# A change to a kernel

A Trainium2 kernel in raw Bass. Each change is traced through the code before it is run; then its result is given, and at the end why.

## The kernel

This version passes the check below. Parts that the changes do not touch are left out, as marked.

~~~python
from contextlib import ExitStack
import concourse.bass as bass
from concourse import mybir
F32 = mybir.dt.float32
F32R = mybir.dt.float32r
I32 = mybir.dt.int32
U32 = mybir.dt.uint32
ALU = mybir.AluOpType
ACT = mybir.ActivationFunctionType
P = 128
EPS = 1e-5
M_START = -1e38
def tower(nc, x, table, ln1_w, ln1_b, ln2_w, ln2_b, decay, first, Wk, Wv, Wr, Wo, Wkf, Wvf, Wrf,
          w_in, b_in, w_out, out):
    B, T = x.shape
    VOCAB, C = table.shape
    HID = Wkf.shape[0]
    NT = T // P
    NH = HID // P
    CB = C - P
    PAIRS = B // 2
    assert T == 512 and P < C <= P + 64 and CB == 64 and HID % P == 0 and B % 2 == 0
    QKV = 5
    H0_SLOTS = 3
    steps = range(-2, PAIRS + 1)
    def has(p):
        return 0 <= p < PAIRS
    CHUNKS = {"qkv": QKV, "mix": NH + 2, "ffn": NH}
    norms = []
    for s in steps:
        for kind, p in (("qkv", s + 1), ("mix", s - 1), ("ffn", s - 1)):
# ... lines 32 to 42 left out
    token_outs = [("attn", 0, 0)]
    for p in range(PAIRS):
        token_outs += [("attn", p, 1), ("chan", p, 0), ("chan", p, 1), ("ffn", p, 0)]
        if has(p + 1):
            token_outs.append(("attn", p + 1, 0))
# ... lines 48 to 54 stand in the diff
        def sem(name):
            return ctx.enter_context(nc.semaphore(name))
        ident = sb("ident", [P, P])
        vec_rows = sb("vec_rows", [5 + NH, C])
        vec_cols = sb("vec_cols", [P, 2, 5])
        b_in_col = sb("b_in_col", [P, NH])
        wu = sb("wu", [P, 2, 2])
        bias_qkv = sb("bias_qkv", [P, QKV])
        bias_half = sb("bias_half", [P, QKV])
        bias_kf = sb("bias_kf", [P, NH])
        minus_half = sb("minus_half", [P, 2 * NT])
        qkv_w = sb("qkv_w", [P, 4, QKV * P], F32R)
        kf_w = sb("kf_w", [P, 4, HID], F32R)
        in_w = sb("in_w", [P, 4, HID], F32R)
        rf_w = sb("rf_w", [P, 4, C], F32R)
# ... lines 70 to 79 left out
        h0 = sb("h0", [P, H0_SLOTS, 2, NT, C])
        resid = sb("resid", [P, 2, NT, C])
# ... lines 82 to 104 left out
        def stage(m, c):
            at = taken[0]
            taken[0] += m * c
            return spare[:, at:at + m * c].rearrange("p (m c) -> p m c", c=c)
        nat_qkv = stage(QKV, C)
# ... lines 110 to 121 left out
        ps_t = ctx.enter_context(nc.psum_tensor("ps_t", [P, 2, T], F32))
        ps_c = ctx.enter_context(nc.psum_tensor("ps_c", [P, 4, T], F32))
# ... lines 124 to 127 left out
        lnb_in = sem("lnb_in")
        nat_qkv_in = sem("nat_qkv_in")
        nat_wo_in = sem("nat_wo_in")
        nat_rf_in = sem("nat_rf_in")
        nat_kf_in = sem("nat_kf_in")
# ... lines 133 to 138 stand in the diff
        h0_cleared = sem("h0_cleared")
        rows_ready = sem("rows_ready")
        edges_ready = sem("edges_ready")
        prep_filled = sem("prep_filled")
        prep_high = sem("prep_high")
        prep_low = sem("prep_low")
# ... lines 145 to 172 left out
        z_ready = sem("z_ready")
        act_step = sem("act_step")
# ... lines 175 to 177 left out
        prep = []
        for m in range(0, QKV, 2):
            prep.append(("split", qkv_w, nat_qkv, m, [P] * min(2, QKV - m), 0))
        prep.append(("wo", None, nat_wo, 0, [P, CB], None))
        prep.append(("rf", rf_w, nat_rf, 0, [P, CB], 1))
        for m in range(0, NH, 2):
            prep.append(("split", kf_w, nat_kf, m, [P, P], 1))
        for m in range(0, NH, 2):
            prep.append(("vf", None, nat_vf, m, [P, P], None))
        for m in range(0, NH, 2):
            prep.append(("split", in_w, nat_in, m, [P, P], None))
        SPLIT_W = {id(qkv_w): nat_qkv_in, id(kf_w): nat_kf_in, id(in_w): nat_in_in}
        PREPS = len(prep) + 2
        def prep_bank(n):
# ... lines 192 to 198 stand in the diff
            sp.dma_start(ids[:], x.rearrange("b (p j) -> p b j", j=NT)).then_inc(ids_in, 16)
            for n, v in enumerate((ln1_w, ln2_w, decay, first, ln2_b)):
                sp.dma_start(vec_rows[n:n + 1, :], v.rearrange("(a c) -> a c", a=1)).then_inc(vecs_in, 16)
            sp.dma_start(vec_rows[5:5 + NH, 0:P], b_in.rearrange("(a c) -> a c", c=P)).then_inc(vecs_in, 16)
            for m, w in enumerate((Wk, Wv, Wr)):
                sp.dma_start(nat_qkv[:, m, :], w[0:P, :]).then_inc(nat_qkv_in, 16)
            for m, half, w in ((3, 0, Wk), (3, 1, Wv), (4, 0, Wr), (4, 1, Wr)):
                sp.dma_start(nat_qkv[64 * half:64 * half + 64, m, :], w[P:C, :]).then_inc(nat_qkv_in, 16)
            sp.dma_start(ln1b_all, ln1_b.partition_broadcast(P)).then_inc(lnb_in, 16)
            sp.dma_start(ln2b_all, ln2_b.partition_broadcast(P)).then_inc(lnb_in, 16)
            for w, nat, s in ((Wo, nat_wo, nat_wo_in), (Wrf, nat_rf, nat_rf_in)):
                sp.dma_start(nat[:, 0, :], w[0:P, :]).then_inc(s, 16)
                sp.dma_start(nat[0:CB, 1, :], w[P:C, :]).then_inc(s, 16)
            sp.dma_start(nat_kf, Wkf.rearrange("(m p) c -> p m c", p=P)).then_inc(nat_kf_in, 16)
            sp.dma_start(nat_vf[:, 0, :], Wvf[0:P, :]).then_inc(nat_vf_in, 16)
# ... lines 214 to 219 stand in the diff
                    sp.dma_start(out[2 * p + q].rearrange("(p j) c -> p (j c)", j=NT),
                                 resid[:, q].rearrange("p j c -> p (j c)")).then_inc(out_stored[q], 16)
            for q in range(2):
                sp.wait_ge(out_stored[q], 16 * PAIRS)
        @block.gpsimd
        def _(pool):
# ... lines 226 to 231 left out
            def clear_rows(p):
                if p >= H0_SLOTS:
                    pool.wait_ge(res_ready, 2 * (p - H0_SLOTS) + 2)
                g.memset(h0[:, p % H0_SLOTS], 0.0).then_inc(h0_cleared, 1)
            def gather(p, q):
                b = 2 * p + q
                pool.wait_ge(h0_cleared, p + 1)
                if b == 0:
                    pool.wait_ge(rows_ready, 1)
                for j in range(NT):
                    g.indirect_dma_start(
                        out=h0[:, p % H0_SLOTS, q, j, :], out_offset=None, in_=table,
                        in_offset=bass.IndirectOffsetOnAxis(ap=rows[:, b * NT + j:b * NT + j + 1], axis=0),
                        bounds_check=VOCAB - 1, oob_is_err=False).then_inc(gathered[b], 16)
            def inv_sqrt(kind, p, q):
                e = norm_no[kind, p, q]
                k = 2 if kind == "qkv" else 1
                if e == 0:
                    pool.wait_ge(consts, 2)
                pool.wait_ge(var_ready, e + 1)
                g.tensor_tensor(rstd[:, e, 0:k, :].rearrange("p k j -> p (k j)"),
                                var_arg[:, e, 0:k, :].rearrange("p k j -> p (k j)"),
                                minus_half[:, 0:k * NT], ALU.pow).then_inc(rstd_ready, 1)
            def first_residual(p, q):
                e = norm_no["qkv", p, q]
# ... lines 257 to 259 left out
                for j in range(NT):
                    ins = g.tensor_scalar(resid[:, q, j, :], h0[:, p % H0_SLOTS, q, j, :],
                                          rstd[:, e, 0, j:j + 1], shift[:, e, 0, j:j + 1], ALU.mult, ALU.add)
                ins.then_inc(x0_ready, 1)
            def second_residual(p, q):
                pool.wait_ge(normed_ready, norm_no["mix", p, q] + 1)
                r = resid[:, q].rearrange("p j c -> p (j c)")
                g.tensor_tensor(r, r, h0[:, p % H0_SLOTS, q].rearrange("p j c -> p (j c)"),
                                ALU.add).then_inc(res_ready, 1)
            def weigh_values(p, j):
                t = tile_no(p, j)
                pool.wait_ge(e_ready, 2 * t + 2)
                if t:
                    pool.wait_ge(st_ready, 4 * t)
                v = val[:, p % 2, j, :].unsqueeze(1).to_broadcast([P, 2, T])
                g.tensor_tensor(ev[:], ex[:, 2:4, :], v, ALU.mult).then_inc(ev_ready, 1)
            def weigh_centre(p, j):
                t = tile_no(p, j)
                pool.wait_ge(w_ready, 2 * t + 2)
                g.tensor_tensor(cen[:, 0, :], cen[:, 1, :], val[:, p % 2, j, :],
                                ALU.mult).then_inc(ecv_ready, 1)
            def weigh_states(p, j, *parts):
                t = tile_no(p, j)
                for n in parts or (0, 1):
                    pool.wait_ge(st_ready, 4 * t + 2 * n + 2)
                    s = st[:, 2 * n:2 * n + 2, :]
                    g.tensor_tensor(s, s, wt[:, t % 2], ALU.mult).then_inc(sw_ready, 1)
            def square(p, q):
                n = chunk_start("mix", p, q)
                for m in range(0, NH, 2):
                    pool.wait_ge(c_freed, n + m + 1)
                    h = hid[:, q, m, :]
                    g.tensor_tensor(h, h, h, ALU.mult).then_inc(even_ready, 1)
            clear_rows(0)
            gather(0, 0)
# ... lines 295 to 325 stand in the diff
                    weigh_values(wkv, 1)
                if has(nxt) and nxt >= H0_SLOTS:
                    clear_rows(nxt)
                if has(mix):
                    inv_sqrt("ffn", mix, 0)
                if has(wkv):
                    weigh_centre(wkv, 1)
                    weigh_states(wkv, 1)
                if has(nxt) and nxt >= H0_SLOTS:
                    gather(nxt, 0)
                if has(mix):
                    inv_sqrt("ffn", mix, 1)
                if has(nxt):
                    if nxt >= H0_SLOTS:
                        gather(nxt, 1)
                    inv_sqrt("qkv", nxt, 0)
                    inv_sqrt("qkv", nxt, 1)
                if has(wkv):
                    first_residual(wkv, 0)
                    inv_sqrt("mix", wkv, 0)
        @block.scalar
        def _(act):
            a = nc.scalar
            own = [0]
            def after(ins):
                own[0] += 1
                ins.then_inc(act_step, 1)
                act.wait_ge(act_step, own[0])
            def prepare(first_item, last_item):
                for n, (kind, dst, nat, m, sizes, ln) in list(enumerate(prep))[first_item:last_item]:
                    bank = prep_bank(n)
# ... lines 357 to 359 left out
                    cols = sum(sizes)
                    if kind == "split" or kind == "rf":
                        if kind == "rf":
                            a.activation(nat_rf_t[:, 0, :], bank[:, 0:C], ACT.Identity).then_inc(act_step, 1)
                            a.activation(nat_rf_t[:, 1, :], bank[:, 256:256 + C], ACT.Identity).then_inc(act_step, 1)
                            own[0] += 2
                        at = m * P
                        sa = 1.0 if ln is None else vec_cols[:, 0, ln:ln + 1]
# ... lines 368 to 377 stand in the diff
                        own[0] += 1
                        act.wait_ge(edges_ready, 3)
                        a.activation(wo_b[0:64, 0, :], bank[64:128, 256:256 + C], ACT.Identity, scale=0.5)\
                            .then_inc(act_step, 1)
                        own[0] += 1
                        a.activation(wo_b[64:128, 1, :], bank[64:128, 256:256 + C], ACT.Identity, scale=0.5)\
                            .then_inc(prep_high, 1)
                    else:
                        a.activation(vf_w[:, m:m + 2, :], bank[:, 0:2 * C].rearrange("p (m c) -> p m c", c=C),
                                     ACT.Identity, scale=0.5).then_inc(prep_high, 1)
            def round_high(kind, p, q):
                e = norm_no[kind, p, q]
                act.wait_ge(t_filled, e + 1)
                if e >= 2:
                    act.wait_ge(c_filled, chunks_to[e - 2])
                a.activation(act_a[:, e % 2, 0, :], ps_t[:, 0], ACT.Identity).then_inc(high_ready, 1)
                a.activation(act_b[64:128, e % 2, :], ps_t[64:128, 1], ACT.Identity).then_inc(high_ready, 1)
# ... lines 395 to 401 stand in the diff
                    act.wait_ge(bias_ready, 1)
                a.activation(key[:, slot, q, :], bank[0], ACT.Identity, bias=bias_qkv[:, 0:1]).then_inc(c_freed, 1)
                act.wait_ge(c_filled, n + 2)
                a.activation(val[:, slot, q, :], bank[1], ACT.Identity, bias=bias_qkv[:, 1:2]).then_inc(c_freed, 1)
                act.wait_ge(c_filled, n + 3)
                a.activation(rec[:, slot, q, :], bank[2], ACT.Tanh, bias=bias_half[:, 2:3], scale=0.5)\
                    .then_inc(c_freed, 1)
                act.wait_ge(c_filled, n + 4)
                mine = slice(64 * q, 64 * q + 64)
                own[0] += 1
                a.activation(key[mine, slot, 2, :], bank[3][0:64], ACT.Identity, bias=bias_qkv[0:64, 3:4])\
                    .then_inc(act_step, 1)
                a.activation(val[mine, slot, 2, :], bank[3][64:128], ACT.Identity, bias=bias_qkv[64:128, 3:4])\
                    .then_inc(c_freed, 1)
                act.wait_ge(c_filled, n + 5)
                a.activation(rec[mine, slot, 2, :], bank[4][mine], ACT.Tanh, bias=bias_half[mine, 4:5], scale=0.5)\
                    .then_inc(c_freed, 1)
            def exp_steps(p, j):
                t, part = tile_no(p, j), j // 2
                act.wait_ge(d_ready, 2 * t + 1)
                a.activation(ex[:, 0:2, :], ex[:, 0:2, :], ACT.Exp, bias=wu[:, part, 0:1]).then_inc(e_ready, 1)
                act.wait_ge(d_ready, 2 * t + 2)
                a.activation(ex[:, 2:4, :], ex[:, 2:4, :], ACT.Exp).then_inc(e_ready, 1)
            def exp_weights(p, j):
                t, part = tile_no(p, j), j // 2
                act.wait_ge(w_arg, 2 * t + 1)
                a.activation(wt[:, t % 2], wt[:, t % 2], ACT.Exp).then_inc(w_ready, 1)
                act.wait_ge(w_arg, 2 * t + 2)
                a.activation(cen[:, 1, :], cen[:, 1, :], ACT.Exp, bias=wu[:, part, 1:2])\
                    .then_inc(w_ready, 1)
            def invert(p, j):
                t = tile_no(p, j)
                act.wait_ge(sum_ready, t + 1)
                d = wt[:, t % 2, 1, :]
                after(a.activation(d, d, ACT.Ln))
                a.activation(d, d, ACT.Exp, scale=-1.0).then_inc(rden_ready, 1)
# ... lines 438 to 445 left out
            def take_gate(p, q, h):
# ... lines 447 to 450 left out
                a.activation(gate[:, q, 2 * h:2 * h + 2, :].rearrange("p j c -> p (j c)"),
                             ps_c[:, (n + NH + h) % RING, 0:2 * C], ACT.Tanh, scale=0.5).then_inc(c_freed, 1)
            def take_ffn(p, q):
                n = chunk_start("ffn", p, q)
                act.wait_ge(o_filled, out_no["chan", p, q] + 2)
                for m in range(NH):
                    act.wait_ge(c_filled, n + m + 1)
                    a.activation(hid[:, q, m, :], ps_c[:, (n + m) % RING], ACT.Gelu, bias=b_in_col[:, m:m + 1])\
# ... lines 459 to 482 stand in the diff
                    own[0] += 1
                    a.activation(rf_bias_h[32:33, :].bitcast(F32R), bank[32:33, 0:C], ACT.Identity)\
                        .then_inc(prep_high, 1)
                if has(mix) and has(prj):
# ... lines 487 to 502 stand in the diff
                    exp_steps(wkv, 1)
                if has(mix):
# ... lines 505 to 511 stand in the diff
                    take_ffn(mix, 0)
                if has(wkv):
                    invert(wkv, 1)
                if has(mix):
                    round_high("ffn", mix, 1)
                    take_ffn(mix, 1)
                if has(nxt):
                    round_high("qkv", nxt, 0)
        @block.vector
        def _(dve):
            v = nc.vector
            own = [0]
            def step(ins):
                own[0] += 1
                ins.then_inc(dve_step, 1)
                return own[0]
            def after(ins):
                dve.wait_ge(dve_step, step(ins))
            def set_up():
# ... lines 531 to 537 left out
                bank = ps_c[:, 0]
                v.tensor_copy(vec_cols[:, 0, :], bank[:, 0:5]).then_inc(cols_ready, 1)
                v.tensor_copy(vec_cols[64:128, 1, :], bank[64:128, 16:21]).then_inc(cols_ready, 1)
                v.tensor_copy(vec_cols[0:64, 1, :], bank[64:128, 16:21]).then_inc(cols_ready, 1)
                v.tensor_copy(b_in_col[:], bank[:, 5:5 + NH]).then_inc(cols_ready, 1)
# ... lines 543 to 558 left out
            def prepare(first_item, last_item):
                for n, (kind, dst, nat, m, sizes, ln) in list(enumerate(prep))[first_item:last_item]:
                    bank = prep_bank(n)
                    if kind not in ("split", "rf"):
                        continue
                    dve.wait_ge(prep_high, n + 1)
                    cols, at = sum(sizes), m * P
                    sa = 1.0 if ln is None else vec_cols[:, 0, ln:ln + 1]
# ... lines 567 to 574 stand in the diff
                        if half:
                            step(ins)
                    ins.then_inc(prep_low, 1)
            def statistics(kind, p, q, src):
                e = norm_no[kind, p, q]
# ... lines 580 to 586 left out
                if kind == "qkv":
                    step(v.tensor_scalar(var_arg[:, e, 1, :], var, 1.0 + EPS, EPS * EPS, ALU.mult, ALU.add))
                v.tensor_scalar(var_arg[:, e, 0, :], var, EPS, None, ALU.add).then_inc(var_ready, 1)
            def normalise(kind, p, q, src):
                e = norm_no[kind, p, q]
                k = 2 if kind == "qkv" else 1
# ... lines 593 to 599 left out
                for j in range(NT):
                    ins = v.tensor_scalar(normed[:, e % 2, j, :], src[:, j, :], rstd[:, e, k - 1, j:j + 1],
                                          shift[:, e, k - 1, j:j + 1], ALU.mult, ALU.add)
                    if j < NT - 1:
                        step(ins)
                ins.then_inc(normed_ready, 1)
            def embed_statistics(p, q):
                dve.wait_ge(gathered[2 * p + q], 16 * NT)
                statistics("qkv", p, q, h0[:, p % H0_SLOTS, q])
            def embed_normalise(p, q):
                normalise("qkv", p, q, h0[:, p % H0_SLOTS, q])
            def split_low(kind, p, q):
                e = norm_no[kind, p, q]
                dve.wait_ge(high_ready, 2 * e + 1)
                v.tensor_tensor(act_a[:, e % 2, 1, :], ps_t[:, 0], act_a[:, e % 2, 0, :].bitcast(F32),
                                ALU.subtract).then_inc(low_ready, 1)
                dve.wait_ge(high_ready, 2 * e + 2)
                v.tensor_tensor(act_b[0:64, e % 2, :], ps_t[64:128, 1], act_b[64:128, e % 2, :].bitcast(F32),
                                ALU.subtract).then_inc(low_ready, 1)
# ... lines 619 to 621 left out
            def maxima(p, j):
                t, part, k = tile_no(p, j), j // 2, key[:, p % 2, j, :]
                w = wu[:, part, 0:1].to_broadcast([P, T])
                dve.wait_ge(c_freed, chunk_end("qkv", p, 1 if j else 0))
                if t:
                    dve.wait_ge(w_arg, 2 * t - 1)
                step(v.tensor_tensor_scan(mx[:, 1:T + 1], w, k, M_START, ALU.add, ALU.max))
                done = step(v.tensor_tensor_scan(bass.AP(mx, 2 * T, [[2 * (T + 1), P], [-1, T]]),
                                                 w, bass.AP(key, ((p % 2) * 3 + j) * T + T - 1, [[6 * T, P], [-1, T]]),
                                                 M_START, ALU.add, ALU.max))
                dve.wait_ge(dve_step, done)
                v.tensor_tensor(ex[:, 0:2, :], mx_excl, mx_incl, ALU.subtract).then_inc(d_ready, 1)
                v.tensor_tensor(ex[:, 2:4, :], k.unsqueeze(1).to_broadcast([P, 2, T]), mx_incl, ALU.subtract)\
                    .then_inc(d_ready, 1)
            def common_max(p, j):
                t, part, k = tile_no(p, j), j // 2, key[:, p % 2, j, :]
                m = cen[:, 0, :]
                if t:
                    dve.wait_ge(sum_ready, t)
                if t >= 2:
                    dve.wait_ge(z_ready, t - 1)
                after(v.tensor_tensor(m, mx[:, 0:T], mx_b[:, 1:T + 1], ALU.max))
                after(v.scalar_tensor_tensor(m, k, wu[:, part, 1:2], m, ALU.add, ALU.max))
                v.tensor_tensor(wt[:, t % 2], mx_excl, m.unsqueeze(1).to_broadcast([P, 2, T]), ALU.subtract)\
                    .then_inc(w_arg, 1)
                v.tensor_tensor(cen[:, 1, :], k, m, ALU.subtract).then_inc(w_arg, 1)
            def back(tile, offset, count):
                return bass.AP(tile[:].tensor, offset, [[tile[:].ap[0][0], P], [-1, count]])
            def scans(p, j):
                t = tile_no(p, j)
                for n, (data, base) in enumerate(((ev, 0), (ex, 2 * T))):
                    if n == 0:
                        dve.wait_ge(ev_ready, t + 1)
                    src = ev[:, 0, :] if n == 0 else ex[:, 2, :]
                    v.tensor_tensor_scan(st[:, 2 * n, 1:T], ex[:, 0, 0:T - 1], src[:, 0:T - 1], 0.0,
                                         ALU.mult, ALU.add).then_inc(st_ready, 1)
                    v.tensor_tensor_scan(back(st, (2 * n + 1) * T + T - 2, T - 1),
                                         back(ex, T + T - 1, T - 1), back(data, base + T + T - 1, T - 1), 0.0,
                                         ALU.mult, ALU.add).then_inc(st_ready, 1)
            def sums(p, j):
                t = tile_no(p, j)
                dve.wait_ge(sw_ready, 2 * t + 2)
                dve.wait_ge(ecv_ready, t + 1)
                s = st[:].rearrange("p (n d) t -> p n d t", d=2)
                after(v.tensor_tensor(wt[:, t % 2], s[:, :, 0, :], s[:, :, 1, :], ALU.add))
                v.tensor_tensor(wt[:, t % 2], wt[:, t % 2], cen[:], ALU.add).then_inc(sum_ready, 1)
            def gated(p, j):
                t = tile_no(p, j)
                dve.wait_ge(rden_ready, t + 1)
                y, r = wt[:, t % 2, 0, :], rec[:, p % 2, j, :]
                after(v.tensor_tensor(y, y, wt[:, t % 2, 1, :], ALU.mult))
                if p:
                    dve.wait_ge(o_filled, out_no["attn", p - 1, min(j, 1)] + 2)
                v.scalar_tensor_tensor(mixed[:, j, :], r, 1.0, y, ALU.add, ALU.mult).then_inc(z_ready, 1)
            def add_attention(p, q):
                n = out_no["attn", p, q]
                dve.wait_ge(x0_ready, 2 * p + q + 1)
                for h in range(2):
                    dve.wait_ge(o_filled, n + h + 1)
                    r = resid[:, q, 2 * h:2 * h + 2, :].rearrange("p j c -> p (j c)")
                    v.tensor_tensor(r, ps_o[:, h, 0:2 * C], r, ALU.add).then_inc(o_freed, 1)
                dve.wait_ge(o_freed, n + 2)
                statistics("mix", p, q, resid[:, q])
            def square(p, q):
                n = chunk_start("mix", p, q)
                for m in range(1, NH, 2):
                    dve.wait_ge(c_freed, n + m + 1)
                    h = hid[:, q, m, :]
                    v.tensor_tensor(h, h, h, ALU.mult).then_inc(odd_ready, 1)
            def add_channel_mix(p, q):
# ... lines 692 to 699 left out
                r = resid[:, q].rearrange("p j c -> p (j c)")
                v.tensor_tensor(r, r, gate[:, q].rearrange("p j c -> p (j c)"), ALU.add).then_inc(h1_ready, 1)
                dve.wait_ge(h1_ready, 2 * p + q + 1)
                statistics("ffn", p, q, resid[:, q])
            def add_ffn(p, q):
                n = out_no["ffn", p, q]
                for h in range(2):
                    dve.wait_ge(o_filled, n + h + 1)
                    r = resid[:, q, 2 * h:2 * h + 2, :].rearrange("p j c -> p (j c)")
                    v.tensor_tensor(r, ps_o[:, h, 0:2 * C], r, ALU.add).then_inc(o_freed, 1)
            def fold_channel_biases():
                dve.wait_ge(nat_kf_in, 16)
                for m in range(NH):
                    fold_bias(bias_kf, nat_kf, ln2b_all, m)
                step(v.tensor_copy(ln2b_rep[:, 0, :], vec_cols[:, 0, 4:5].to_broadcast([P, P])))
                step(v.memset(ln2b_rep[0:64, 1, :], 0.0))
                v.tensor_copy(ln2b_rep[64:128, 1, :], vec_cols[64:128, 1, 4:5].to_broadcast([64, P]))\
                    .then_inc(bias_ready, 1)
            set_up()
            set_edges()
            embed_statistics(0, 0)
            prepare(0, 1)
            embed_normalise(0, 0)
            prepare(1, 3)
            embed_statistics(0, 1)
            split_low("qkv", 0, 0)
            dve.wait_ge(lnb_in, 32)
            dve.wait_ge(nat_qkv_in, 16 * 7)
            for m in range(QKV):
# ... lines 729 to 777 stand in the diff
                    scans(wkv, 1)
# ... lines 779 to 785 stand in the diff
                if has(wkv):
                    sums(wkv, 1)
                if has(mix):
                    normalise("ffn", mix, 1, resid[:, 1])
                if has(nxt):
                    embed_statistics(nxt, 0)
                    embed_statistics(nxt, 1)
                if has(mix):
                    split_low("ffn", mix, 1)
# ... lines 795 to 802 stand in the diff
                    add_ffn(mix, 0)
                if has(wkv):
                    add_attention(wkv, 0)
                if has(nxt):
                    split_low("qkv", nxt, 0)
# ... lines 808 to 810 left out
        def _(pe):
            mm = nc.tensor.matmul
            def turn(dst, src, rows_in):
                return nc.tensor.transpose(dst, src, ident[0:rows_in, 0:rows_in])
            def prepare(first_item, last_item):
                for n, (kind, dst, nat, m, sizes, ln) in list(enumerate(prep))[first_item:last_item]:
                    bank = prep_bank(n)
                    if kind == "split":
                        sem_in = SPLIT_W[id(dst)]
# ... lines 820 to 822 left out
                    if n >= 5:
                        pe.wait_ge(prep_high, n - 1)
                        pe.wait_ge(prep_low, splits(n - 1))
                    at = 0
                    if kind == "vf":
                        for i in range(2):
                            c = slice((m + i) * P, (m + i + 1) * P)
                            turn(bank[:, i * C:i * C + P], nat[:, 0, c], P)
                            ins = turn(bank[:, i * C + P:i * C + C], nat[0:CB, 1, c], CB)
                    else:
                        for i, size in enumerate(sizes):
                            turn(bank[:, at:at + size], nat[0:size, m + i, 0:P], size)
                            ins = turn(bank[:, 256 + at:256 + at + size], nat[0:size, m + i, C - P:C], size)
                            at += size
                    ins.then_inc(prep_filled, 1)
            def transposes(kind, p, q):
                e = norm_no[kind, p, q]
                pe.wait_ge(normed_ready, e + 1)
                if e:
                    pe.wait_ge(low_ready, 2 * e)
                for j in range(NT):
                    cols = slice(j, T, NT) if kind == "qkv" else slice(j * P, (j + 1) * P)
                    turn(ps_t[:, 0, cols], normed[:, e % 2, j, 0:P], P)
                    ins = turn(ps_t[:, 1, cols], normed[:, e % 2, j, C - P:C], P)
                ins.then_inc(t_filled, 1)
            def project(kind, p, q, w, chunks):
# ... lines 849 to 852 left out
                for m in range(chunks):
                    if n + m >= RING:
                        pe.wait_ge(c_freed, n + m + 1 - RING)
                    o, c = ps_c[:, (n + m) % RING], slice(m * P, (m + 1) * P)
# ... lines 857 to 861 left out
            def gate_rows(p, q, halves=(0, 1)):
                e = norm_no["mix", p, q]
                n = chunk_start("mix", p, q) + NH
                for h in halves:
                    pe.wait_ge(c_freed, n + h + 1 - RING)
                    for i in range(2):
                        tok = slice((2 * h + i) * P, (2 * h + i + 1) * P)
                        o = ps_c[:, (n + h) % RING, i * C:(i + 1) * C]
                        high, low, b = act_a[:, e % 2, 0, tok], act_a[:, e % 2, 1, tok], act_b[:, e % 2, tok]
                        mm(o, high, rf_w[:, 0, :], start=True, stop=False)
                        mm(o, high, rf_w[:, 1, :], start=False, stop=False)
                        mm(o, low, rf_w[:, 0, :], start=False, stop=False)
                        mm(o, b, rf_w[:, 2, :], start=False, stop=False)
                        mm(o, b, rf_w[:, 3, :], start=False, stop=False)
                        ins = mm(o, rf_pick[:], rf_bias[:], start=False, stop=True)
# ... lines 877 to 883 stand in the diff
                    for i in range(2):
                        o, tok = ps_o[:, h, i * C:(i + 1) * C], slice(2 * h + i, T, NT)
                        mm(o, mixed[:, q, tok], wo_a[:], start=True, stop=False)
                        ins = mm(o, mixed[:, 2, tok], wo_b[:, q, :], start=False, stop=True)
                    ins.then_inc(o_filled, 1)
            def hidden_out(kind, p, q, w, tiles, chunk_ready):
                n = out_no[kind, p, q]
                for j in tiles:
# ... lines 892 to 895 left out
                    for m in range(NH):
                        if j == 0:
                            pe.wait_ge(*chunk_ready(m))
                        ins = mm(o, hid[:, q, m, j * P:(j + 1) * P], w[:, m, :],
                                 start=(m == 0), stop=(m == NH - 1))
                    if i == 1:
                        ins.then_inc(o_filled, 1)
# ... lines 903 to 906 left out
                hidden_out("ffn", p, q, out_w, range(NT),
                           lambda m: (c_freed, chunk_start("ffn", p, q) + m + 1))
            pe.wait_ge(consts, 1)
            pe.wait_ge(vecs_in, 16 * 6)
            turn(ps_c[:, 0, 0:5 + NH], vec_rows[:, 0:P], 5 + NH)
# ... lines 912 to 938 stand in the diff
                    o = prep_bank(len(prep))[:, 0:C]
                    mm(o, ln2b_rep[:, 0, :], nat_rf_t[:, 0, :], start=True, stop=False)
                    mm(o, ln2b_rep[:, 1, :], nat_rf_t[:, 1, :], start=False, stop=True).then_inc(prep_filled, 1)
                    pe.wait_ge(prep_low, splits(len(prep)) + 1)
# ... lines 943 to 948 stand in the diff
                if has(mix) and not has(prj):
                    transposes("mix", mix, 1)
                if has(mix):
                    project("mix", mix, 1, kf_w, NH)
                    channel_out(mix, 0)
                    gate_rows(mix, 1)
# ... lines 955 to 960 stand in the diff
                    project("ffn", mix, 1, in_w, NH)
                if has(wkv):
                    attention_out(wkv, 0)
                if has(nxt):
                    transposes("qkv", nxt, 0)
# ... lines 966 to 987 left out
~~~

## The check

Each version is built for the chip and then run in the instruction-level simulator with its race detector on. The run must end, and the outputs must be finite and agree with the reference within bounds. A version can fail by a data race, a semaphore race, a deadlock, NaN or inf, wrong values, a read of memory that it has not written, or a refusal by the build. The simulator fills memory that was never written with NaN and refuses most reads of bytes that still belong to an earlier tile.

## Change 1, to the kernel above

~~~diff
--- before.py
+++ after.py
@@ -48,7 +48,7 @@
         token_outs.append(("ffn", p, 1))
     out_no = {key: 2 * n for n, key in enumerate(token_outs)}
     def tile_no(p, j):
-        return 3 * p + (j + 1) % 3
+        return 3 * p + (0, 2, 1)[j]
     with ExitStack() as ctx:
         def sb(name, shape, dt=F32):
             return ctx.enter_context(nc.sbuf_tensor(name, shape, dt))
@@ -133,6 +133,8 @@
         nat_in_in = sem("nat_in_in")
         nat_vf_in = sem("nat_vf_in")
         out_w_in = sem("out_w_in")
+        mix_halves_in = sem("mix_halves_in")
+        ffn_halves_in = sem("ffn_halves_in")
         gathered = [sem(f"gathered{b}") for b in range(B)]
         out_stored = [sem(f"out_stored{q}") for q in range(2)]
         consts = sem("consts")
@@ -192,7 +194,6 @@
             return ps_c[:, n + 1] if n < 3 else ps_o[:, (n - 3) % 2]
         def splits(k):
             return sum(item[0] in ("split", "rf") for item in prep[:k])
-        PREP_SLOTS = {-1: ((5, 7), (7, 9)), 0: ((9, 11), (11, len(prep)))}
         block = ctx.enter_context(nc.Block())
         @block.sync
         def _(sp):
@@ -214,6 +215,10 @@
             sp.dma_start(nat_vf[0:CB, 1, :], Wvf[P:C, :]).then_inc(nat_vf_in, 16)
             sp.dma_start(nat_in, w_in.rearrange("(m p) c -> p m c", p=P)).then_inc(nat_in_in, 16)
             sp.dma_start(out_w[:], w_out.rearrange("(m p) c -> p m c", p=P)).then_inc(out_w_in, 16)
+            for items, w, copied in ((8, rf_w, mix_halves_in), (8, kf_w, mix_halves_in),
+                                     (len(prep), in_w, ffn_halves_in)):
+                sp.wait_ge(prep_low, splits(items))
+                sp.dma_start(w[0:64, 2:4, :].bitcast(F32), w[64:128, 2:4, :].bitcast(F32)).then_inc(copied, 16)
             for p in range(PAIRS):
                 for q in range(2):
                     sp.wait_ge(o_freed, out_no["ffn", p, q] + 2)
@@ -295,31 +300,41 @@
             gather(0, 1)
             inv_sqrt("qkv", 0, 0)
             inv_sqrt("qkv", 0, 1)
-            for s in steps[1:]:
+            clear_rows(1)
+            gather(1, 0)
+            weigh_values(0, 0)
+            weigh_centre(0, 0)
+            gather(1, 1)
+            weigh_states(0, 0)
+            weigh_values(0, 2)
+            inv_sqrt("qkv", 1, 0)
+            inv_sqrt("qkv", 1, 1)
+            weigh_centre(0, 2)
+            weigh_states(0, 2)
+            clear_rows(2)
+            gather(2, 0)
+            gather(2, 1)
+            for s in steps[2:]:
                 mix, wkv, nxt = s - 1, s, s + 2
-                if has(nxt) and nxt < H0_SLOTS:
-                    clear_rows(nxt)
-                    gather(nxt, 0)
-                    gather(nxt, 1)
                 if has(mix):
                     first_residual(mix, 1)
                     second_residual(mix, 0)
-                if has(wkv):
+                if has(wkv) and s > 0:
+                    weigh_values(wkv, 0)
+                if has(mix):
+                    inv_sqrt("mix", mix, 1)
+                if has(wkv) and s > 0:
+                    weigh_centre(wkv, 0)
+                    weigh_states(wkv, 0)
+                if has(mix):
+                    second_residual(mix, 1)
+                if has(wkv) and s > 0:
                     weigh_values(wkv, 2)
                 if has(mix):
-                    inv_sqrt("mix", mix, 1)
-                if has(wkv):
+                    square(mix, 0)
+                if has(wkv) and s > 0:
                     weigh_centre(wkv, 2)
                     weigh_states(wkv, 2)
-                if has(mix):
-                    second_residual(mix, 1)
-                if has(wkv):
-                    weigh_values(wkv, 0)
-                if has(mix):
-                    square(mix, 0)
-                if has(wkv):
-                    weigh_centre(wkv, 0)
-                    weigh_states(wkv, 0)
                 if has(mix):
                     square(mix, 1)
                 if has(wkv):
@@ -368,10 +383,12 @@
                         sb_ = 1.0 if ln is None else vec_cols[64:128, 1, ln:ln + 1]
                         a.activation(dst[:, 0, at:at + cols], bank[:, 0:cols], ACT.Identity, scale=sa)\
                             .then_inc(act_step, 1)
+                        own[0] += 1
+                        if n < 3:
+                            a.activation(dst[0:64, 2, at:at + cols], bank[64:128, 256:256 + cols],
+                                         ACT.Identity, scale=sb_).then_inc(act_step, 1)
+                            own[0] += 1
                         a.activation(dst[64:128, 2, at:at + cols], bank[64:128, 256:256 + cols],
-                                     ACT.Identity, scale=sb_).then_inc(act_step, 1)
-                        own[0] += 2
-                        a.activation(dst[0:64, 2, at:at + cols], bank[64:128, 256:256 + cols],
                                      ACT.Identity, scale=sb_).then_inc(prep_high, 1)
                     elif kind == "wo":
                         a.activation(wo_a[:], bank[:, 0:C], ACT.Identity, scale=0.5).then_inc(act_step, 1)
@@ -395,7 +412,7 @@
             def take_qkv(p, q):
                 n, slot = chunk_start("qkv", p, q), p % 2
                 if p >= 2:
-                    act.wait_ge(z_ready, tile_no(p - 2, q) + 1)
+                    act.wait_ge(z_ready, 3 * (p - 1))
                 bank = [ps_c[:, (n + i) % RING] for i in range(QKV)]
                 act.wait_ge(c_filled, n + 1)
                 if n == 0:
@@ -459,24 +476,34 @@
                         .then_inc(c_freed, 1)
             prepare(0, 5)
             round_high("qkv", 0, 0)
-            for s in steps[1:]:
+            take_qkv(0, 0)
+            exp_steps(0, 0)
+            round_high("qkv", 0, 1)
+            exp_weights(0, 0)
+            prepare(5, 7)
+            take_qkv(0, 1)
+            prepare(7, 9)
+            exp_steps(0, 2)
+            invert(0, 0)
+            exp_weights(0, 2)
+            round_high("qkv", 1, 0)
+            for s in steps[2:]:
                 mix, wkv, prj, nxt = s - 1, s, s + 1, s + 2
                 if has(prj):
                     round_high("qkv", prj, 1)
                     take_qkv(prj, 0)
-                if s in PREP_SLOTS:
-                    prepare(*PREP_SLOTS[s][0])
-                if has(wkv):
-                    exp_steps(wkv, 2)
+                if s == 0:
+                    prepare(9, 11)
+                if has(wkv) and s > 0:
+                    exp_steps(wkv, 0)
                 if has(mix):
                     round_high("mix", mix, 0)
                 if has(prj):
                     take_qkv(prj, 1)
-                if has(wkv):
-                    exp_weights(wkv, 2)
-                if s in PREP_SLOTS:
-                    prepare(*PREP_SLOTS[s][1])
+                if has(wkv) and s > 0:
+                    exp_weights(wkv, 0)
                 if s == 0:
+                    prepare(11, len(prep))
                     act.wait_ge(prep_filled, PREPS)
                     bank = prep_bank(len(prep))
                     a.activation(rf_bias[0:1, :], bank[0:1, 0:C], ACT.Identity).then_inc(act_step, 1)
@@ -487,16 +514,16 @@
                     round_high("mix", mix, 1)
                 if has(mix):
                     take_mix(mix, 0)
-                if has(wkv):
-                    exp_steps(wkv, 0)
+                if has(wkv) and s > 0:
+                    exp_steps(wkv, 2)
                 if has(mix):
                     take_gate(mix, 0, 0)
                     take_gate(mix, 0, 1)
                 if has(mix) and not has(prj):
                     round_high("mix", mix, 1)
-                if has(wkv):
-                    invert(wkv, 2)
-                    exp_weights(wkv, 0)
+                if has(wkv) and s > 0:
+                    invert(wkv, 0)
+                    exp_weights(wkv, 2)
                 if has(mix):
                     take_mix(mix, 1)
                 if has(wkv):
@@ -505,7 +532,7 @@
                     take_gate(mix, 1, 0)
                     take_gate(mix, 1, 1)
                 if has(wkv):
-                    invert(wkv, 0)
+                    invert(wkv, 2)
                     exp_weights(wkv, 1)
                 if has(mix):
                     round_high("ffn", mix, 0)
@@ -567,8 +594,9 @@
                     sb_ = 1.0 if ln is None else vec_cols[64:128, 1, ln:ln + 1]
                     step(v.scalar_tensor_tensor(dst[:, 1, at:at + cols], bank[:, 0:cols], sa,
                                                 dst[:, 0, at:at + cols].bitcast(F32), ALU.mult, ALU.subtract))
-                    for half in (1, 0):
-                        ins = v.scalar_tensor_tensor(dst[64 * half:64 * half + 64, 3, at:at + cols],
+                    for half in (1, 0) if n < 3 else (0,):
+                        rows_out = slice(0, 64) if half else slice(64, 128)
+                        ins = v.scalar_tensor_tensor(dst[rows_out, 3, at:at + cols],
                                                      bank[64:128, 256:256 + cols], sb_,
                                                      dst[64:128, 2, at:at + cols].bitcast(F32),
                                                      ALU.mult, ALU.subtract)
@@ -729,49 +757,60 @@
                 fold_bias(bias_qkv, nat_qkv, ln1b_all, m)
             v.tensor_scalar(bias_half[:], bias_qkv[:], 0.5, None, ALU.mult).then_inc(bias_ready, 1)
             embed_normalise(0, 1)
-            for s in steps[1:]:
+            maxima(0, 0)
+            split_low("qkv", 0, 1)
+            common_max(0, 0)
+            prepare(3, 7)
+            scans(0, 0)
+            maxima(0, 2)
+            prepare(7, 9)
+            sums(0, 0)
+            common_max(0, 2)
+            embed_statistics(1, 0)
+            embed_statistics(1, 1)
+            scans(0, 2)
+            embed_normalise(1, 0)
+            embed_normalise(1, 1)
+            gated(0, 0)
+            split_low("qkv", 1, 0)
+            fold_channel_biases()
+            for s in steps[2:]:
                 mix, wkv, prj, nxt = s - 1, s, s + 1, s + 2
                 if has(prj):
                     split_low("qkv", prj, 1)
-                if s == -1:
-                    prepare(3, 5)
-                if s in PREP_SLOTS:
-                    prepare(*PREP_SLOTS[s][0])
                 if has(mix):
                     normalise("mix", mix, 0, resid[:, 0])
-                if has(wkv):
+                if has(wkv) and s > 0:
+                    maxima(wkv, 0)
+                if has(mix):
+                    add_attention(mix, 1)
+                if has(wkv) and s > 0:
+                    common_max(wkv, 0)
+                if has(mix):
+                    split_low("mix", mix, 0)
+                    normalise("mix", mix, 1, resid[:, 1])
+                if has(wkv) and s > 0:
+                    scans(wkv, 0)
                     maxima(wkv, 2)
                 if has(mix):
-                    add_attention(mix, 1)
-                if has(wkv):
+                    split_low("mix", mix, 1)
+                if has(wkv) and s > 0:
+                    sums(wkv, 0)
                     common_max(wkv, 2)
-                if s in PREP_SLOTS:
-                    prepare(*PREP_SLOTS[s][1])
+                    scans(wkv, 2)
+                    gated(wkv, 0)
+                if has(mix):
+                    square(mix, 0)
+                if has(wkv):
+                    maxima(wkv, 1)
+                    sums(wkv, 2)
+                    common_max(wkv, 1)
                 if s == 0:
+                    prepare(9, len(prep))
                     dve.wait_ge(prep_high, len(prep) + 1)
                     v.tensor_tensor(rf_bias[32:33, :], prep_bank(len(prep))[32:33, 0:C],
                                     rf_bias_h[32:33, :], ALU.subtract).then_inc(prep_low, 1)
                 if has(mix):
-                    split_low("mix", mix, 0)
-                    normalise("mix", mix, 1, resid[:, 1])
-                if has(wkv):
-                    scans(wkv, 2)
-                    maxima(wkv, 0)
-                if has(mix):
-                    split_low("mix", mix, 1)
-                if has(wkv):
-                    sums(wkv, 2)
-                    common_max(wkv, 0)
-                    scans(wkv, 0)
-                if has(wkv):
-                    gated(wkv, 2)
-                if has(mix):
-                    square(mix, 0)
-                if has(wkv):
-                    maxima(wkv, 1)
-                    sums(wkv, 0)
-                    common_max(wkv, 1)
-                if has(mix):
                     square(mix, 1)
                     add_channel_mix(mix, 0)
                 if has(wkv):
@@ -779,7 +818,7 @@
                 if has(mix):
                     normalise("ffn", mix, 0, resid[:, 0])
                 if has(wkv):
-                    gated(wkv, 0)
+                    gated(wkv, 2)
                 if has(mix):
                     split_low("ffn", mix, 0)
                     add_channel_mix(mix, 1)
@@ -795,8 +834,6 @@
                 if has(nxt):
                     embed_normalise(nxt, 0)
                     embed_normalise(nxt, 1)
-                if s == -1:
-                    fold_channel_biases()
                 if has(wkv):
                     gated(wkv, 1)
                 if has(mix):
@@ -877,7 +914,7 @@
                     ins.then_inc(c_filled, 1)
             def attention_out(p, q):
                 n = out_no["attn", p, q]
-                pe.wait_ge(z_ready, tile_no(p, q) + 1)
+                pe.wait_ge(z_ready, tile_no(p, 1 if q else 2) + 1)
                 for h in range(2):
                     if n + h >= 2:
                         pe.wait_ge(o_freed, n + h - 1)
@@ -912,27 +949,31 @@
             turn(ps_c[:, 0, 16:21], vec_rows[0:5, C - P:C], 5).then_inc(prep_filled, 1)
             prepare(0, 5)
             transposes("qkv", 0, 0)
-            for s in steps[1:]:
+            pe.wait_ge(prep_low, splits(3))
+            project("qkv", 0, 0, qkv_w, QKV)
+            transposes("qkv", 0, 1)
+            prepare(5, 7)
+            project("qkv", 0, 1, qkv_w, QKV)
+            prepare(7, 9)
+            transposes("qkv", 1, 0)
+            for s in steps[2:]:
                 mix, wkv, prj, nxt = s - 1, s, s + 1, s + 2
                 if has(prj):
                     transposes("qkv", prj, 1)
                 if has(prj) and has(mix):
                     attention_out(mix, 1)
                 if has(prj):
-                    if prj == 0:
-                        pe.wait_ge(prep_low, splits(3))
                     project("qkv", prj, 0, qkv_w, QKV)
-                if s in PREP_SLOTS:
-                    prepare(*PREP_SLOTS[s][0])
+                if s == 0:
+                    prepare(9, 11)
                 if has(mix):
                     transposes("mix", mix, 0)
                 if has(mix) and not has(prj):
                     attention_out(mix, 1)
                 if has(prj):
                     project("qkv", prj, 1, qkv_w, QKV)
-                if s in PREP_SLOTS:
-                    prepare(*PREP_SLOTS[s][1])
                 if s == 0:
+                    prepare(11, len(prep))
                     pe.wait_ge(bias_ready, 2)
                     pe.wait_ge(prep_high, len(prep))
                     pe.wait_ge(prep_low, splits(len(prep) - 1))
@@ -943,6 +984,8 @@
                     pe.wait_ge(out_w_in, 16)
                 if has(mix) and has(prj):
                     transposes("mix", mix, 1)
+                if mix == 0:
+                    pe.wait_ge(mix_halves_in, 16 * 2)
                 if has(mix):
                     project("mix", mix, 0, kf_w, NH)
                     gate_rows(mix, 0)
@@ -955,6 +998,9 @@
                     channel_out(mix, 1, range(NT - 1))
                     transposes("ffn", mix, 0)
                     channel_out(mix, 1, [NT - 1])
+                if mix == 0:
+                    pe.wait_ge(ffn_halves_in, 16)
+                if has(mix):
                     project("ffn", mix, 0, in_w, NH)
                     transposes("ffn", mix, 1)
                     ffn_out(mix, 0)
~~~

### Trace

1. Hunks in order.
- `tile_no` maps j=0,2,1 to 0,1,2.
- Semaphores `mix_halves_in` and `ffn_halves_in` are new, and `PREP_SLOTS` goes.
- SP gets three SBUF-to-SBUF DMAs over `rf_w`, `kf_w`, `in_w` slots 2:4.
- Pool: the first two tiles of pair 0 and slots 1 and 2 of `h0` move into a prologue; the loop swaps tiles 0 and 2.
- ACT prep: rows 0:64 of slot 2 are written only for n<3. `take_qkv` waits `3 * (p - 1)`. A prologue is added and the tiles swapped.
- DVE prep: rows 0:64 of slot 3 only for n<3. Prologue, swap, and `fold_channel_biases` moves.
- PE: `attention_out` wait, prologue, and two waits on the copies.

2. Tile numbers. Does each counter still name the right tile? The order on Pool, ACT and DVE is j=0,2,1 everywhere, so pair p has t=3p, 3p+1, 3p+2. `attention_out(p,0)` reads `mixed[:,0]` and `mixed[:,2]` and waits `z_ready` at 3p+2, after gated 0 and 2. `attention_out(p,1)` waits 3p+3. Both match.

3. On `c_freed`, `maxima(p,0)` waits only for `chunk_end("qkv", p, 0)`. It reads key 0, written by `take_qkv(p,0)`. Key 2 has one half from each q and key 1 comes from q=1; both wait for the q=1 end. This closes.

4. `take_qkv(p,q)` for p>=2 overwrites slot p%2. For p=2 it waits 3: all tiles of pair 0 gated. `rec` is read in `gated`; `val` reads reach z through `ecv_ready` and `sum_ready`. Could it block? For p=2 it stands at s=1, while `gated(0,1)` stands at s=0 on DVE and depends on no ACT work of s=1. No cycle.

5. `wt`, `cen`, `mx`, `ex` reuse. `common_max(0,2)`, t=1, waits `sum_ready` 1 after `sums(0,0)`, and uses `wt[1]`. `common_max(0,1)`, t=2, waits `z_ready` 1; `gated(0,0)` ends in the prologue. `maxima(0,2)` rewrites `ex` after `scans(0,0)`, which waited `ev_ready` 1, so Pool has read `ex[:,2:4]`. `maxima(0,1)` precedes `sums(0,2)`, but `mx` was last read in `common_max(0,2)` and `sums` uses only `st`, `wt`, `cen`. Middle trip p=1: t=3 needs z 2, already 3.

6. `mixed` reuse: `gated(p,0)` waits for attn(p-1,0), `gated(p,2)` for attn(p-1,1), issued at the top of the PE step s=p. That precedes on PE the projects, and its only need is z 3p from the last step. No cycle.

7. Preparation list. The old slots cut at 5, 7, 9, 11, and the list has 5 items plus three groups of ceil(NH/2). HID is not printed. With C=192 and HID=768, NH=6: kf is 5..7, vf 8..10, in 11..13, length 14. Then `splits(8)`=7 and `splits(14)`=10. PREPS=16 equals one vector turn, 14 items and the bias item.

8. Who writes rows 0:64 of slots 2 and 3 now? For n<3 ACT and DVE still do; `(1, 0) if n < 3 else (0,)` gives two writes, rows 0:64 then 64:128, `prep_low` on the last. For others the DMA does. SP waits `prep_low` 7, reached after item 7 on DVE, which waited `prep_high` 8, so ACT's slot 2 is ordered too. The third waits 10, reached after item 13; the bias makes 11 later. Sources 64:128 and destinations 0:64 are disjoint. Both sides are bitcast to F32, so there is no cast; the Trainium skill (DMA page) ties a cast to GpSimd, not a plain copy.

9. Readers. `project("mix",0)` and `gate_rows` follow `mix_halves_in` 32, the full count of both DMAs; `in_w` follows `ffn_halves_in` 16. The DMA page warns about partial counts when two DMAs share a semaphore; here the wait takes the whole total. Neither wait lies inside something SP needs: SP needs DVE prep at s=0, the first PE wait is at s=1.

10. `own` on ACT for n>=3: one `act_step`, one add. For n<3: two and two. Matches.

11. PE prep banks. n=6 needs `prep_high` 5 and `prep_low` 4: item 4 is in DVE `prepare(3,7)`. n=8 needs `prep_low` 6, item 6, same call. n=13 needs 8, item 11, in `prepare(9, len)` at s=0. The bias needs 9, item 12. Bank `ps_o` is first used for attention after `prep_low` 11.

12. Prologue cycle search. PE: `project(0,0)`, `transposes(0,1)` (normed 2, low 2), `prepare(5,7)`. ACT: `take_qkv(0,0)`, `exp_steps(0,0)` (d_ready 2 from `maxima(0,0)`), `round_high(0,1)`, `exp_weights(0,0)`, `prepare(5,7)`. DVE: `maxima(0,0)`, `split_low(0,1)`, `common_max(0,0)`, `prepare(3,7)`. Each need stands earlier. PE `project(0,1)` then has its split. DVE `scans(0,0)` needs Pool `weigh_values(0,0)`, behind `gather(1,0)` only. DVE `maxima(0,2)` needs `take_qkv(0,1)`, ahead of ACT `prepare(7,9)`. Good.

13. Later prologue. DVE `sums(0,0)` needs `weigh_states(0,0)`; Pool then waits in `weigh_values(0,2)` for e_ready 4, ACT after `maxima(0,2)`. Pool `inv_sqrt(qkv,1,*)` needs `embed_statistics(1,*)`, which DVE reaches after `common_max(0,2)`. `scans(0,2)` needs ev 2, done before. `embed_normalise` needs rstd, before `weigh_centre(0,2)` on Pool. `gated(0,0)` needs `invert(0,0)`, ready at sum 1. PE `transposes(1,0)` gets normed 3 and low 4; ACT `round_high(1,0)` and DVE `split_low(1,0)` follow.

14. s=0. DVE `sums(0,2)` needs Pool `weigh_states(0,2)`, in the prologue and fed by `scans(0,2)`. Then `common_max(0,1)` and `prepare(9,14)`; ACT reaches prep 11 without DVE's later work. `exp_steps(0,1)`, `invert(0,2)`, `exp_weights(0,1)` follow. Exits at s=PAIRS skip all wkv work.

15. `clear_rows(2)` and `gather(2, …)` are unguarded, so PAIRS>=3 is needed; B is not printed, though the slot-reuse branch suggests more pairs. The backing of `spare` is left out; `stage` views might share bytes with a buffer now written earlier, such as `ex` or `mixed`. No printed line shows an overlap.

16. Weighing: every traced count and order closes. The riskiest new access is the read of `rf_w`/`kf_w` rows 0:64, closed by `pe.wait_ge(mix_halves_in, 16 * 2)`. The residue is the hidden aliasing and sizes. The forecast is a pass.

Verdict before the run: it passes the check (chance of passing: 83 in 100).

### Result

The version passed the check.

## Why change 1 passed

A near version failed with a semaphore race:

~~~text
SemaphoreRace: PE (I-2778) waits for semaphore $110 halves_in >= 32, which can be met by SP (I-78) (incremented it to 16), SP (I-79) (incremented it to 32) and also by SP (I-79) (incremented it to 32), SP (I-81) (incremented it to 48): on hardware the wait may pass after either.
~~~

From that version to this one:

~~~diff
--- before.py
+++ after.py
@@ -134,5 +134,6 @@
         nat_vf_in = sem("nat_vf_in")
         out_w_in = sem("out_w_in")
-        halves_in = sem("halves_in")
+        mix_halves_in = sem("mix_halves_in")
+        ffn_halves_in = sem("ffn_halves_in")
         gathered = [sem(f"gathered{b}") for b in range(B)]
         out_stored = [sem(f"out_stored{q}") for q in range(2)]
@@ -215,8 +216,8 @@
             sp.dma_start(nat_in, w_in.rearrange("(m p) c -> p m c", p=P)).then_inc(nat_in_in, 16)
             sp.dma_start(out_w[:], w_out.rearrange("(m p) c -> p m c", p=P)).then_inc(out_w_in, 16)
-            for items, weights in ((8, (rf_w, kf_w)), (len(prep), (in_w,))):
+            for items, w, copied in ((8, rf_w, mix_halves_in), (8, kf_w, mix_halves_in),
+                                     (len(prep), in_w, ffn_halves_in)):
                 sp.wait_ge(prep_low, splits(items))
-                for w in weights:
-                    sp.dma_start(w[0:64, 2:4, :].bitcast(F32), w[64:128, 2:4, :].bitcast(F32)).then_inc(halves_in, 16)
+                sp.dma_start(w[0:64, 2:4, :].bitcast(F32), w[64:128, 2:4, :].bitcast(F32)).then_inc(copied, 16)
             for p in range(PAIRS):
                 for q in range(2):
@@ -985,5 +986,5 @@
                     transposes("mix", mix, 1)
                 if mix == 0:
-                    pe.wait_ge(halves_in, 16 * 2)
+                    pe.wait_ge(mix_halves_in, 16 * 2)
                 if has(mix):
                     project("mix", mix, 0, kf_w, NH)
@@ -999,5 +1000,5 @@
                     channel_out(mix, 1, [NT - 1])
                 if mix == 0:
-                    pe.wait_ge(halves_in, 16 * 3)
+                    pe.wait_ge(ffn_halves_in, 16)
                 if has(mix):
                     project("ffn", mix, 0, in_w, NH)
~~~

The riskiest new access is the PE read of rows 0:64 of slots 2 and 3 in `rf_w` and `kf_w`. For these weights ACT and DVE no longer write those rows, so an SP copy from rows 64:128 must do it. `sp.wait_ge(prep_low, splits(items))` protects the sources.

The readers are kept right by `pe.wait_ge(mix_halves_in, 16 * 2)` together with the destination table `(8, rf_w, mix_halves_in), (8, kf_w, mix_halves_in), (len(prep), in_w, ffn_halves_in)`. Only two copies raise `mix_halves_in`, so 32 is its whole total and cannot be reached without both. `ffn_halves_in` has one copy and a wait for 16.

The near version put all three copies on `halves_in`. Nothing held the `in_w` copy until PE had passed its wait for 32, or until the first two copies had raised `halves_in`. The message names that case: 32 can be met by I-78 and I-79, or by I-79 and I-81. By the order of issue I-78 is likely the `rf_w` copy and I-81 the `in_w` copy, which could stand in for it. The deciding rule is in the message, and the Trainium skill's DMA page agrees: copies in flight on one semaphore can fill each other's count. A read of unfinished rows on a chip was not run.

The trace in hindsight. The forecast was right. Step 9 decided it: both mix copies are the full count of 32, and the third copy has its own wait for 16. It did not spell out that one shared semaphore would have failed.

Step 6, "its only need is z 3p": false; `attention_out` also waits `o_freed` at n+h-1. "Top of the PE step" fails for the last pair, where it follows `transposes("mix", mix, 0)`.
Step 10, "for n>=3: one `act_step`, one add": false for item 4, of kind "rf", which also writes `nat_rf_t` twice and so makes three increments and three adds; the counts still match.
Step 12, "behind `gather(1,0)` only": false; `clear_rows(1)` also stands ahead.

HID=768 in step 7 and the norm numbering in steps 12 and 13 rested on left-out facts. The pass settles the doubts of step 15 about at least three pairs and aliasing of `spare` as far as the check sees.

To carry over. When engine writes are replaced by DMA copies, list every copy that raises each semaphore and check that no later copy, ordered neither after the wait nor after the increments it counts, can supply part of the awaited count. Give such a copy its own semaphore.
